# A change to a kernel

A Trainium2 kernel in raw Bass. Each change is traced through the code before it is run; then its result is given, and at the end why.

## The inputs

From the reference program:

~~~python
kernel_name = 'mk_seq_postln_d1_jaxref_r4_d4c86f'
_drawn_inputs = setup_inputs
def setup_inputs(seed: int=0):
    np.random.seed(seed)
    _w = jnp.asarray
    def _L0_attn_setup():
        import jax, jax.numpy as jnp
        import numpy as np
        B, T, D = (2, 512, 1024)
        H = 32
        HKV = 1
        HD = D // H
        key = jax.random.key(seed)
        ks = jax.random.split(key, 9)
        s = lambda fan_in: 1.0 / np.sqrt(fan_in)
        return {'x': jax.random.normal(ks[0], (B, T, D), dtype=jnp.float32), 'wq_w': jax.random.normal(ks[1], (H * HD, D), dtype=jnp.float32) * s(D), 'wq_b': jax.random.normal(ks[2], (H * HD,), dtype=jnp.float32) * 0.02, 'wk_w': jax.random.normal(ks[3], (HKV * HD, D), dtype=jnp.float32) * s(D), 'wk_b': jax.random.normal(ks[4], (HKV * HD,), dtype=jnp.float32) * 0.02, 'wv_w': jax.random.normal(ks[5], (HKV * HD, D), dtype=jnp.float32) * s(D), 'wv_b': jax.random.normal(ks[6], (HKV * HD,), dtype=jnp.float32) * 0.02, 'wo_w': jax.random.normal(ks[7], (D, H * HD), dtype=jnp.float32) * s(H * HD), 'wo_b': jax.random.normal(ks[8], (D,), dtype=jnp.float32) * 0.02}
    _L0_attn_in = _L0_attn_setup()
    def _L0_ffn_setup():
        import jax, jax.numpy as jnp
        import numpy as np
        FP8_MAX = 448.0
        EPS = 1e-12
        key = jax.random.key(seed)
        kx, kw = jax.random.split(key)
        x = jax.random.normal(kx, (8, 512, 1024), dtype=jnp.float32)
        weight = jax.random.normal(kw, (1024, 1024), dtype=jnp.float32) * 0.02
        return {'x': x, 'weight': weight}
    _L0_ffn_in = _L0_ffn_setup()
    _d = {'L0_attn_x': _L0_attn_in['x'], 'L0_attn_wq_w': _L0_attn_in['wq_w'], 'L0_attn_wq_b': _L0_attn_in['wq_b'], 'L0_attn_wk_w': _L0_attn_in['wk_w'], 'L0_attn_wk_b': _L0_attn_in['wk_b'], 'L0_attn_wv_w': _L0_attn_in['wv_w'], 'L0_attn_wv_b': _L0_attn_in['wv_b'], 'L0_attn_wo_w': _L0_attn_in['wo_w'], 'L0_attn_wo_b': _L0_attn_in['wo_b'], 'L0_ffn_weight': _L0_ffn_in['weight']}
    _x0 = _d['L0_attn_x']
    _d['L0_attn_x'] = jax.random.normal(jax.random.fold_in(jax.random.key(seed), 1), (2, 2048, 1024), dtype=_x0.dtype)
    del _x0
    return _d
def setup_inputs(seed=0):
    import zlib
    import numpy as np
    out = dict(_drawn_inputs(seed))
    spreads = {}
    factors = {'L0_attn_wq_b': 31.818, 'L0_attn_wk_b': 64.0, 'L0_attn_wo_b': 3.015}
    for name, (base, spread) in spreads.items():
        noise = np.random.default_rng([zlib.crc32(name.encode()), seed]).standard_normal(out[name].shape)
        drawn = base * np.exp(spread * noise) if base else spread * noise
        out[name] = jnp.asarray(drawn.astype(out[name].dtype))
    for name, factor in factors.items():
        out[name] = (out[name] * factor).astype(out[name].dtype)
    return out
~~~

## The kernel

This version passes the check below. Parts that the changes do not touch are left out, as marked.

~~~python
from contextlib import ExitStack
import concourse.bass as bass
from concourse import mybir
F32 = mybir.dt.float32
F32R = mybir.dt.float32r
BF16 = mybir.dt.bfloat16
I32 = mybir.dt.int32
ALU = mybir.AluOpType
ACT = mybir.ActivationFunctionType
AX = mybir.AxisListType
RMAX = bass.bass_isa.ReduceOp.max
P = 128
FP8_MAX = 448.0
SCALE_EPS = 1e-12
LN_EPS = 1e-5
EXP_SAFE = 60.0
MASKED = -3.0e38
def build(nc, x_t, x, w_qkv, b_qkv, w_o, b_o, w_f, out, B, T, H):
    D = x.shape[1]
    HD = D // H
    KT = D // P
    NB = 512
    TB = B * T // NB
    JB = T // NB
    QT = NB // P
    TT = T // P
    TILES = B * TT
    HG = P // HD
    G = H // HG
    MT = G + 1
    NH = D // 512
    SR = 3 * HD
    SM = SR + 2
    SCALE = float(HD) ** -0.5
    SAFE_NORMS = (EXP_SAFE / SCALE) ** 2
    SLOTS = QT
    TILES_KEPT = 4
    REPS = HD // HG
    FIXED = 4 + HG
    LN = 6
    LN2 = 6
    assert HG == 4 and NH == 2 and TB == KT and G == 2 * QT and JB % 2 == 0 and TT % 2 == 0 and TILES % 4 == 0
    q_hi_d = nc.dram_tensor("q_hi_d", (TB, H * HD, NB), F32).ap()
    q_lo_d = nc.dram_tensor("q_lo_d", (TB, H * HD, NB), F32).ap()
    max_d = nc.dram_tensor("max_d", (2, TB, H, NB), F32).ap()
    wf_sim_d = nc.dram_tensor("wf_sim_d", (P, KT, D), F32).ap()
    x1_d = nc.dram_tensor("x1_d", (TILES, P, D), F32).ap()
# ... lines 48 to 50 left out
    def sem(name):
        return ctx.enter_context(nc.semaphore(name))
    with ctx:
        def sb(name, shape, dt=F32, stack=ctx):
            return stack.enter_context(nc.sbuf_tensor(name, shape, dt))
# ... lines 56 to 58 left out
        small = sb("small", [P, 32])
# ... lines 60 to 90 left out
            xt_lo = (xt_lo0, xt_lo1)
            wo_stage = xt_raw[:].rearrange("p (s a) n -> p s (a n)", s=4)
        with ExitStack() as s:
            wo_hi = sb("wo_hi", [P, KT, D], F32R, s)
            bo_parts = sb("bo_parts", [P, D], F32R, s)
            wo_lo = sb("wo_lo", [P, KT, D], F32R, s)
            piece = sb("piece", [P, D], F32, s)
            q_st2 = sb("q_st2", [SM, 2 * HG, 2 * P], F32R, s)
            r_den = sb("r_den", [P, P], F32, s)
            share = sb("share", [P, P], F32R, s)
            s.enter_context(nc.sbuf_tensor("wo_stage_rest", [P, 2 * D - 2 * P], F32))
            q_st0 = sb("q_st0", [SM, 2 * HG, 2 * P], F32R, s)
            q_st1 = sb("q_st1", [SM, 2 * HG, 2 * P], F32R, s)
            acc = sb("acc", [P, 2, HG, NB], F32, s)
            keys = sb("keys", [SM, TB, NB], F32R, s)
            with ExitStack() as s_maxima:
                q_m = sb("q_m", [SR, 2, T], F32R, s_maxima)
                row_max = sb("row_max", [P, TT], F32, s_maxima)
                max_hi = sb("max_hi", [TT, P], F32R, s_maxima)
                max_lo = sb("max_lo", [TT, P], F32R, s_maxima)
            prob = sb("prob", [P, SLOTS, HG, NB], F32, s)
            att = sb("att", [P, TILES_KEPT, KT, P], F32, s)
            att_hi = sb("att_hi", [P, KT, P], F32R, s)
            att_lo = sb("att_lo", [P, KT, P], F32R, s)
            res = sb("res", [P, 2, D], F32, s)
            q_st = [t[:].rearrange("p h (c n) -> p (h c) n", n=P) for t in (q_st0, q_st1, q_st2)]
        with ExitStack() as s:
            wf_hi = sb("wf_hi", [P, KT, D], F32R, s)
            s.enter_context(nc.sbuf_tensor("bo_place", [P, D], F32))
            wf_lo = sb("wf_lo", [P, KT, D], F32R, s)
            s.enter_context(nc.sbuf_tensor("res_place", [P, D], F32))
            wf = sb("wf", [P, KT, D], F32, s)
# ... lines 123 to 129 left out
        bank = ctx.enter_context(nc.psum_tensor("bank", [P, 8, 512], F32))
        Y_BANK, DEN_BANK, KV_BANK = 7, 6, 6
# ... lines 132 to 141 left out
        qkv_done = sem("qkv_done")
# ... lines 143 to 171 left out
        wo_hi_cut, wo_cut = sem("wo_hi_cut"), sem("wo_cut")
        bo_in = sem("bo_in")
        fixed = sem("fixed")
        bo_cut = sem("bo_cut")
# ... lines 176 to 186 left out
        att_hi_cut = sem("att_hi_cut")
        att_cut = sem("att_cut")
        y_done = sem("y_done")
# ... lines 190 to 195 left out
        piece_in = sem("piece_in")
        piece_clip = sem("piece_clip")
        piece_sent = sem("piece_sent")
# ... lines 199 to 211 left out
        PAIR = 2 * (TT + 1)
# ... lines 213 to 224 left out
        STEPS = len(steps)
        BATCHES = STEPS // 2
        BATCHES_OVER = 5
        SLOTS_OVER = 2 * BATCHES_OVER
# ... lines 229 to 234 left out
        for n in range(len(groups)):
            moved_at.setdefault((begins[n] + lengths[n] - 1) // 2 * 2 + 3, []).append(n)
        last_group = {q: n for n, (q, u) in enumerate(groups)}
        def places(q):
            p, second = divmod(q, 2)
            if p < len(pairs) - 2:
                names = (21, 24, 30, 30, 32, 38, 38, 39, 44, 45) if second else (4, 6, 12, 12, 14, 20, 20, 22, 27, 28)
                base = (p + 1) * PAIR
            elif p == len(pairs) - 2:
                names = (17, 20, 24, 24, 26, 30, 30, 31, 34, 35) if second else (4, 6, 10, 10, 12, 16, 16, 18, 22, 23)
                base = (p + 1) * PAIR
            else:
                names = (39, 40, 40, 40, 40, 40, 40, 40, 41, 42) if second else (31, 34, 34, 34, 36, 36, 36, 37, 40, 41)
                base = p * PAIR
            return [base + at for at in names]
        def at_place(name):
            return {places(q)[name]: q for q in range(TILES)}
        SPLIT, HALF0, HALF0_END, SUM0, HALF1, HALF1_END, SUM1, DEVIATION, SCALE_ROW, LARGEST = range(10)
        split_at, sum0_at, sum1_at, deviation_at = at_place(SPLIT), at_place(SUM0), at_place(SUM1), at_place(DEVIATION)
        scale_at, largest_at = at_place(SCALE_ROW), at_place(LARGEST)
        fillers = {}
        for q in range(TILES):
            at = places(q)
            for half, first, last in ((0, at[HALF0], at[HALF0_END]), (1, at[HALF1], at[HALF1_END])):
                for place in range(first // 2, last // 2 + 1):
                    fillers.setdefault(place, []).append((q, half, place - first // 2, (last - first) // 2 + 1))
        PIECE_EVERY, PIECE_CLIP = 6, 4
        def tile_row(q):
            return tiles[q][0] * TT + tiles[q][1]
        def key_tile(s):
            n, t = steps[s]
            b, i = tiles[groups[n][0]]
            return b * TT + (i if t == 0 else t - 1)
        def attended(n):
            q, u = groups[n]
            return flat(att[:, q % TILES_KEPT, u * HG:(u + 1) * HG])
        def y_bank(q, half):
            return DEN_BANK if q == TILES - 1 and half == 1 else Y_BANK
        def wait_apart(eng, semaphore, value):
            eng.wait_ge(semaphore, value)
            eng.sem_inc(passed, 1)
        def one(ap):
            return ap.rearrange("p a n -> p (a n)")
        def flat(ap):
            return ap.rearrange("p k n -> p (k n)")
        block = ctx.enter_context(nc.Block())
        @block.sync
        def _(sp):
            sp.dma_start(bias[:], b_qkv).then_inc(b_in, 16)
            def load_w(m):
                if m >= 2:
                    sp.wait_ge(w_cut, m - 1)
                sp.dma_start(w_stage[:, m % 2], w_qkv[:, m]).then_inc(w_in[m % 2], 16)
# ... lines 288 to 292 left out
            for m in range(1, MT):
                load_w(m)
            sp.dma_start(wf_tile[:], w_f[:, 0]).then_inc(wf_tile_in, 16)
            with sp.Fori(1, TB) as tb:
                for half in range(2):
# ... lines 298 to 301 left out
                sp.wait_ge(wf_tile_read, tb + 1)
                sp.dma_start(wf_tile[:], one(w_f[:, bass.ds(tb, 1)])).then_inc(wf_tile_in, 16)
            sp.wait_ge(xt_cut, 2 * TB + 2)
            for k in range(4):
                sp.dma_start(wo_stage[:, k], w_o[:, k]).then_inc(wo_in[k], 16)
            sp.wait_ge(qkv_done, (TB + 1) * MT + 1)
            sp.dma_start(piece[:], b_o).then_inc(bo_in, 16)
            q_hi_h = q_hi_d.rearrange("t (h p) n -> t p h n", p=HD)
            q_lo_h = q_lo_d.rearrange("t (h p) n -> t p h n", p=HD)
            def part_of(n):
                q, u = groups[n]
                b, i = tiles[q]
                return b * JB + i // QT, slice(u * H // 2, (u + 1) * H // 2), slice(i % QT * P, (i % QT + 1) * P)
            def load_queries(n):
                tb, heads, cols = part_of(n)
                for rows, src in ((0, q_hi_h), (HD, q_lo_h), (2 * HD, q_hi_h)):
                    sp.dma_start(q_st[n % 3][rows:rows + HD].bitcast(F32), src[tb, :, heads, cols]).then_inc(q_in[n % 3], 16)
            def load_maxima(n):
                tb, heads, cols = part_of(n)
                sp.dma_start(q_st[n % 3][SR:SM].bitcast(F32), max_d[:, tb, heads, cols]).then_inc(q_in[n % 3], 16)
            for s in part_sent:
                sp.wait_ge(s, 32 * (JB * G // 2 + 1))
            sp.wait_ge(qkv_done, (TB + 1) * MT)
            load_queries(0)
            for k in range(4, KT):
                sp.wait_ge(wo_cut, k - 3)
                sp.dma_start(wo_stage[:, k % 4], w_o[:, k]).then_inc(wo_in[k % 4], 16)
            sp.wait_ge(zeros_sent, 32 * H * TB // P)
            sp.wait_ge(flag_ready, 1)
            sp.wait_ge(qkv_done, (TB + 2) * MT)
            sp.sem_inc(project_over, 1)
            needed = sp.value_load(flag[0:1, 0:1], min_val=0, max_val=1)
            with sp.If(needed == 1):
# ... lines 335 to 350 left out
                tb, heads, cols = part_of(0)
                sp.dma_start(q_st[0][SR:SM].bitcast(F32), max_d[:, tb, heads, cols]).then_inc(m_first, 16)
                sp.wait_ge(m_first, 16)
            sp.wait_ge(q_in[0], 48)
# ... lines 355 to 357 left out
            load_maxima(1)
            sp.wait_ge(wo_cut, KT)
            load_queries(2)
            load_maxima(2)
            sp.wait_ge(bo_cut, 2)
            for s in range(STEPS + SLOTS_OVER):
                if s < STEPS:
# ... lines 365 to 368 left out
                        load_maxima(n + 2)
                k, place = divmod(s, PIECE_EVERY)
                if k < KT:
                    if place == 0:
                        if k >= 1:
                            sp.wait_ge(piece_sent, 16 * k)
                        sp.dma_start(piece[:], w_f[:, k]).then_inc(piece_in, 16)
                    if place == PIECE_CLIP + 1:
                        sp.wait_ge(piece_clip, 2 * k + 2)
                        sp.dma_start(wf_sim_d[:, k], piece[:]).then_inc(piece_sent, 16)
                if s in split_at:
                    q = split_at[s]
                    if q >= 2:
                        sp.wait_ge(x1_sent[q % 2], 16 * (q // 2))
                        sp.wait_ge(measured, q - 1)
                    sp.dma_start(res[:, q % 2], x_tiles[tile_row(q)]).then_inc(res_in[q % 2], 16)
                if s - 1 in scale_at:
                    q = scale_at[s - 1]
                    sp.wait_ge(scaled, q + 1)
                    sp.dma_start(x1_d[tile_row(q)], res[:, q % 2]).then_inc(x1_sent[q % 2], 16)
            sp.wait_ge(spread_done, len(groups))
            sp.wait_ge(piece_sent, 16 * KT)
            for k in range(KT):
                sp.dma_start(wf[:, k], wf_sim_d[:, k]).then_inc(wf_in[k], 16)
            sp.wait_ge(x1_sent[1], 16 * 4)
            for r in range(4):
                sp.dma_start(x1[:, r], x1_d[r]).then_inc(x1_in[r], 16)
            for i in range(2):
                sp.wait_ge(x1_sent[i], 16 * (TILES // 2))
            with sp.Fori(1, TILES // 4) as i:
                for r in range(4):
                    sp.wait_ge(f_read, i * 4 + r + 1)
                    sp.dma_start(x1[:, r], x1_d[bass.ds(i * 4 + r, 1)].rearrange("a p d -> p (a d)")).then_inc(x1_in[r], 16)
            for i in range(2):
                sp.wait_ge(y_sent[i], 16 * (TILES // 2 + 1))
        @block.gpsimd
        def _(pool):
            pool.sem_inc(xt_cut, 2)
            nc.gpsimd.memset(ident[:], 0.0).then_inc(consts, 1)
            nc.gpsimd.memset(mask_bf[:], 0.0).then_inc(consts, 1)
            nc.gpsimd.memset(head_sum[:].bitcast(F32), 0.0).then_inc(consts, 1)
            nc.gpsimd.memset(zeros[:], 0.0).then_inc(consts, 1)
            nc.gpsimd.memset(exponent[:], -0.5).then_inc(consts, 1)
# ... lines 412 to 428 left out
            def inverse_deviation(moments, done, before):
                wait_apart(pool, done, before + (NH + 1))
                nc.gpsimd.tensor_scalar(moments[:, 1:2], moments[:, 1:2], LN_EPS, None, ALU.add).then_inc(done, 1)
                wait_apart(pool, done, before + (NH + 2))
                nc.gpsimd.tensor_tensor(moments[:, 2:3], moments[:, 1:2], exponent[:], ALU.pow).then_inc(done, 1)
            def shift_of(moments, done, before):
                wait_apart(pool, done, before + (NH + 3))
                nc.gpsimd.tensor_scalar(moments[:, 3:4], moments[:, 0:1], moments[:, 2:3], -1.0, ALU.mult, ALU.mult).then_inc(done, 1)
            def cut_x(i, r):
                tb = i * 2 + r
                wait_apart(pool, qkv_done, tb * MT + MT)
                if r == 1:
                    pool.wait_ge(w_cut, MT)
                for half in range(2):
                    k = slice(half * KT // 2, (half + 1) * KT // 2)
                    u = tb * 2 + half
                    wait_apart(pool, xt_in, u * 16 + 16)
                    nc.gpsimd.tensor_copy(xt_hi[:, r, k], xt_raw[:, k]).then_inc(xt_hi_cut, 1)
                    pool.wait_ge(xt_hi_cut, u + 1)
                    nc.gpsimd.tensor_tensor(xt_lo[r][:, k], xt_raw[:, k], xt_hi[:, r, k].bitcast(F32), ALU.subtract).then_inc(xt_cut, 1)
            cut_x(0, 1)
            with pool.Fori(1, TB // 2) as i:
                for r in range(2):
                    cut_x(i, r)
            for pair in range(TB // 2):
                blocks = slice(2 * pair, 2 * pair + 2)
                pool.wait_ge(k_sq, 2 * pair + 2)
                nc.gpsimd.tensor_copy(keys[0:SR, blocks], kv[0:SR, blocks]).then_inc(k_hi_cut, 1)
            nc.gpsimd.memset(keys[SR:SM].bitcast(F32), -1.0).then_inc(fixed, 1)
            nc.gpsimd.memset(q_st[0][SR:SM].bitcast(F32), 0.0).then_inc(q_zeroed, 1)
            pool.wait_ge(q_zeroed, 1)
            pool.wait_ge(fixed, FIXED)
            pool.wait_ge(bound_steps, 4)
            nc.gpsimd.partition_all_reduce(small[:, 3:6], small[:, 0:3], P, RMAX).then_inc(bound_all, 1)
            pool.wait_ge(wo_cut, KT)
            nc.gpsimd.memset(share[:].bitcast(F32), 2.0 / P).then_inc(fixed, 1)
            for s in range(STEPS + SLOTS_OVER):
                if s < STEPS and steps[s][1] == 0:
                    for p in range(2):
                        pool.wait_ge(p_done, 2 * s + p + 3)
                        tri = prob[:, s % SLOTS, 2 * p:2 * p + 2].rearrange("p g (a n) -> p (g a) n", n=P)
                        nc.gpsimd.affine_select(out=tri, in_=tri, compare_op=ALU.is_ge, fill=0.0, base=0,
                                                pattern=[[0, 2 * HG], [1, P]], channel_multiplier=-1).then_inc(masked, 1)
                if s in split_at:
                    q = split_at[s]
                    pool.wait_ge(att_hi_cut, q + 1)
                    nc.gpsimd.tensor_tensor(att_lo[:], att[:, q % TILES_KEPT], att_hi[:].bitcast(F32), ALU.subtract).then_inc(att_cut, 1)
                if s in deviation_at:
                    q = deviation_at[s]
                    inverse_deviation(moments[:, q % 2], ln1, q * LN)
                    shift_of(moments[:, q % 2], ln1, q * LN)
            pool.wait_ge(scale_steps, 1)
            nc.gpsimd.partition_all_reduce(small[:, 9:10], small[:, 8:9], P, RMAX).then_inc(g_all, 1)
            pool.wait_ge(scale_steps, 4)
            pool.wait_ge(sim_ready, 2)
            def clip(i, r):
                n = i * 4 + r
                pool.wait_ge(x1_in[r % 4], i * 16 + 16 * (r // 4 + 1))
                wait_apart(pool, t_done, n + 1)
                nc.gpsimd.tensor_scalar(x_sim[:, r % 2], x1[:, r % 4], small[:, 14:15], FP8_MAX, ALU.mult, ALU.min).then_inc(sim_ready, 1)
                wait_apart(pool, sim_ready, n * 2 + 1)
                nc.gpsimd.tensor_scalar(x_sim[:, r % 2], x_sim[:, r % 2], -FP8_MAX, None, ALU.max).then_inc(sim_ready, 1)
            clip(0, 1)
            with pool.Fori(0, TILES // 4 - 1) as i:
# ... lines 493 to 501 left out
        def _(act):
# ... lines 503 to 519 left out
            def send(tb, m):
                act.wait_ge(lo_cut, tb * G + (m + 3))
                rows = slice(m * P, (m + 1) * P)
                act.dma_start(q_hi_d[bass.ds(tb, 1), rows].rearrange("a p n -> p (a n)"), part_hi[:, m % 2].bitcast(F32)).then_inc(part_sent[m % 2], 16)
                act.dma_start(q_lo_d[bass.ds(tb, 1), rows].rearrange("a p n -> p (a n)"), part_lo[:, m % 2].bitcast(F32)).then_inc(part_sent[m % 2], 16)
            def add_bias(tb, m, at):
                act.wait_ge(qkv_done, tb * MT + (at + 1 + 2 * MT))
                if m == G:
                    nc.scalar.activation(one(kv[:, bass.ds(tb, 1)]), bank[:, KV_BANK], ACT.Identity, bias=bias[:, m:m + 1]).then_inc(raw_ready, 1)
                else:
                    u = tb * G + m
                    act.wait_ge(lo_cut, u + 1)
                    nc.scalar.activation(raw[:, m % 2], bank[:, m % 2], ACT.Identity, bias=bias[:, m:m + 1]).then_inc(raw_ready, 1)
                    act.wait_ge(norm_done, u + 1)
                    nc.scalar.activation(sq[:, m % 2], bank[:, m % 2], ACT.Square, bias=bias[:, m:m + 1]).then_inc(sq_ready, 1)
# ... lines 535 to 539 left out
            def square_keys(tb):
                act.wait_ge(centred, tb // JB + 1)
                if tb >= 2:
                    act.wait_ge(k_norm_done, tb - 1)
                nc.scalar.activation(k_square[0:HD, tb % 2], kv[0:HD, tb], ACT.Square).then_inc(k_sq, 1)
            def upper_wo(k):
                act.wait_ge(wo_in[k % 4], 16 * (k // 4 + 1))
                nc.scalar.activation(wo_hi[:, k], wo_stage[:, k % 4], ACT.Copy).then_inc(wo_hi_cut, 1)
            add_bias(TB - 1, G, 0)
            for m in range(G):
# ... lines 550 to 560 left out
            with act.If(needed == 1):
                act.sem_inc(m_sent, 32 * JB)
                with act.Fori(0, B) as b:
                    with act.Fori(0, H) as h:
                        act.wait_ge(m_lo_cut, b * H + h + 2)
                        for c, part in ((0, max_hi), (1, max_lo)):
                            for j in range(JB):
                                act.dma_start(max_d[c].rearrange("t h (q p) -> (t h) q p", p=P)[bass.ds(b * (JB * H) + j * H + h, 1)].rearrange("a q p -> (a q) p"),
                                              part[j * QT:(j + 1) * QT].bitcast(F32)).then_inc(m_sent, 16)
            act.wait_ge(bo_in, 16)
            nc.scalar.activation(bo_parts[:], piece[:], ACT.Copy).then_inc(bo_cut, 1)
            for s in range(STEPS + SLOTS_OVER):
                if s < STEPS:
                    act.wait_ge(pv_done, s + 1)
                    act.wait_ge(acc_done, s + 1)
                    for p in range(2):
                        act.wait_ge(s_done, 2 * s + p + 2)
                        nc.scalar.activation(prob[:, s % SLOTS, 2 * p:2 * p + 2], bank[:, 2 * p:2 * p + 2], ACT.Exp, scale=SCALE).then_inc(p_done, 1)
                for n in moved_at.get(s, []):
# ... lines 580 to 584 left out
                    if q >= TILES_KEPT:
                        act.wait_ge(att_cut, q - TILES_KEPT + 1)
                    nc.scalar.activation(attended(n), bank[:, 4 + n % 2], ACT.Copy).then_inc(pv_moved, 1)
                if s in split_at:
                    q = split_at[s]
                    act.wait_ge(att_ready, last_group[q] + 3)
                    act.wait_ge(y_done, 2 * q)
                    nc.scalar.activation(att_hi[:], att[:, q % TILES_KEPT], ACT.Copy).then_inc(att_hi_cut, 1)
                if s in scale_at:
                    q = scale_at[s]
                    act.wait_ge(ln1, q * LN + LN)
                    nc.scalar.activation(res[:, q % 2], res[:, q % 2], ACT.Identity, bias=moments[:, q % 2, 3:4], scale=moments[:, q % 2, 2:3]).then_inc(scaled, 1)
            act.wait_ge(y_done, 2 * TILES)
            for k in range(KT):
                act.wait_ge(wf_in[k], 16)
                nc.scalar.activation(wf_hi[:, k], wf[:, k], ACT.Copy).then_inc(wf_hi_cut, 1)
            def upper(r, n):
                act.wait_ge(t_done, n + 3)
                act.wait_ge(f_done, n + 1)
                nc.scalar.activation(xs_hi[:, r % 2].rearrange("p k n -> p (k n)"),
                                     bank[:, 2 * (r % 2):2 * (r % 2) + 2].rearrange("p k n -> p (k n)"), ACT.Copy).then_inc(t_hi, 1)
            def store(r, n):
                act.wait_ge(ln2, n * LN2 + 6)
                act.dma_start(out_tiles[bass.ds(n, 1)].rearrange("a p d -> p (a d)"), y2[:, r % 2]).then_inc(y_sent[r % 2], 16)
# ... lines 609 to 619 left out
        def _(dve):
            def moments_of(z, stats, moments, done, before):
                for h in range(NH):
                    nc.vector.bn_stats(stats[:, h], z[:, h * 512:(h + 1) * 512]).then_inc(done, 1)
                wait_apart(dve, done, before + NH)
                nc.vector.bn_aggr(moments[:, 0:2], stats[:]).then_inc(done, 1)
            def normalise(z, moments, done, before):
                dve.wait_ge(done, before + (NH + 3))
                nc.vector.tensor_scalar(z, z, moments[:, 0:1], moments[:, 2:3], ALU.subtract, ALU.mult).then_inc(done, 1)
# ... lines 629 to 635 left out
            def lower_x(half):
                k = slice(half * KT // 2, (half + 1) * KT // 2)
                dve.wait_ge(xt_hi_cut, half + 1)
                nc.vector.tensor_tensor(xt_lo[0][:, k], xt_raw[:, k], xt_hi[:, 0, k].bitcast(F32), ALU.subtract).then_inc(xt_cut, 1)
# ... lines 640 to 647 left out
            def norm(tb, m):
                dve.wait_ge(norm_done, tb * G + (m + 3))
                nc.vector.reduce_max(norms[:, bass.ds(tb, 1), m:m + 1].rearrange("p a b -> p (a b)"), bank[:, 2 + m % 2], AX.X).then_inc(norm_read, 1)
            def cut_queries(tb, m, at):
                u = tb * G + m
                dve.wait_ge(raw_ready, tb * MT + (at + 3))
                dve.wait_ge(part_sent[m % 2], tb * (16 * G) + 32 * (m // 2 + 1))
                nc.vector.tensor_copy(part_hi[:, m % 2], raw[:, m % 2]).then_inc(hi_cut, 1)
                dve.wait_ge(hi_cut, u + 1)
                nc.vector.tensor_tensor(part_lo[:, m % 2], raw[:, m % 2], part_hi[:, m % 2].bitcast(F32), ALU.subtract).then_inc(lo_cut, 1)
                if m >= 1:
                    norm(tb, m - 1)
                if m == 1:
                    dve.wait_ge(wf_tile_in, tb * 16 + 16)
                    nc.vector.tensor_reduce(amax_w[:, bass.ds(tb, 1)], wf_tile[:], AX.X, ALU.max, apply_absolute_value=True).then_inc(wf_tile_read, 1)
            def sum_keys(tb, at):
                dve.wait_ge(raw_ready, tb * MT + (at + 3))
                nc.vector.reduce_sum(centre_part[0:SR, bass.ds(tb, 1)], one(kv[0:SR, bass.ds(tb, 1)]), AX.X).then_inc(k_summed, 1)
# ... lines 666 to 670 left out
            def centre_keys(b):
                keys = kv[0:SR, b * JB:(b + 1) * JB]
                dve.wait_ge(k_summed, TB + 2 * b)
                nc.vector.reduce_sum(centre[0:SR, b:b + 1], centre_part[0:SR, b * JB:(b + 1) * JB], AX.X).then_inc(k_summed, 1)
                dve.wait_ge(k_summed, TB + 2 * b + 1)
                nc.vector.tensor_scalar(centre[0:SR, b:b + 1], centre[0:SR, b:b + 1], 1.0 / T, None, ALU.mult).then_inc(k_summed, 1)
                dve.wait_ge(k_summed, TB + 2 * b + 2)
                nc.vector.tensor_scalar(keys, keys, centre[0:SR, b:b + 1], None, ALU.subtract).then_inc(centred, 1)
            def lower_keys(pair):
                blocks = slice(2 * pair, 2 * pair + 2)
                dve.wait_ge(k_hi_cut, pair + 1)
                nc.vector.tensor_tensor(keys[2 * HD:SR, blocks], kv[2 * HD:SR, blocks], keys[2 * HD:SR, blocks].bitcast(F32), ALU.subtract).then_inc(k_lo_cut, 1)
            def key_norm(tb):
                dve.wait_ge(k_norm_done, tb + 1)
                nc.vector.reduce_max(norms[:, tb, G:MT], bank[:, 6 + tb % 2], AX.X).then_inc(k_norm_read, 1)
            def lower_wo(k):
                dve.wait_ge(wo_hi_cut, k + 1)
                nc.vector.tensor_tensor(wo_lo[:, k], wo_stage[:, k % 4], wo_hi[:, k].bitcast(F32), ALU.subtract).then_inc(wo_cut, 1)
# ... lines 689 to 725 left out
            with dve.If(needed == 1):
# ... lines 727 to 729 left out
                with dve.Fori(0, B) as b:
                    with dve.Fori(0, H) as h:
# ... lines 732 to 739 left out
                        dve.wait_ge(m_hi_cut, n + 1)
                        nc.vector.tensor_tensor(max_lo[:], bank[0:TT, 0, 0:P], max_hi[:].bitcast(F32), ALU.subtract).then_inc(m_lo_cut, 1)
            def invert(n):
                dve.wait_ge(den_done, n + 3)
                nc.vector.reciprocal(r_den[:], bank[:, DEN_BANK, 0:P]).then_inc(den_read, 1)
            def normalise_group(n):
                dve.wait_ge(spread_done, n + 1)
                dve.wait_ge(pv_moved, n + 3)
                nc.vector.tensor_tensor(attended(n), attended(n), bank[:, DEN_BANK], ALU.mult).then_inc(att_ready, 1)
            def add_residual(q, half):
                cols = slice(half * 512, (half + 1) * 512)
                dve.wait_ge(y_done, 2 * q + half + 1)
                dve.wait_ge(res_in[q % 2], 16 * (q // 2 + 1))
                nc.vector.tensor_tensor(res[:, q % 2, cols], bank[:, y_bank(q, half)], res[:, q % 2, cols], ALU.add).then_inc(y_read, 1)
            dve.wait_ge(bo_cut, 1)
            nc.vector.tensor_tensor(bo_parts[P // 2:P], piece[P // 2:P], bo_parts[P // 2:P].bitcast(F32), ALU.subtract).then_inc(bo_cut, 1)
            for s in range(STEPS + SLOTS_OVER):
                if s < STEPS:
                    n, t = steps[s]
                    new = prob[:, s % SLOTS]
                    if t <= 1:
                        dve.wait_ge(den_done, n + 1)
# ... lines 762 to 773 left out
                    invert(group_of_den[s // 2])
                if s % 2 == 0 and s // 2 - 1 in group_of_den:
                    normalise_group(group_of_den[s // 2 - 1])
                k, place = divmod(s, PIECE_EVERY)
                if k < KT and place == PIECE_CLIP:
                    dve.wait_ge(piece_in, 16 * (k + 1))
                    nc.vector.tensor_scalar(piece[:], piece[:], small[:, 15:16], FP8_MAX, ALU.mult, ALU.min).then_inc(piece_clip, 1)
                    dve.wait_ge(piece_clip, 2 * k + 1)
                    nc.vector.tensor_scalar(piece[:], piece[:], -FP8_MAX, None, ALU.max).then_inc(piece_clip, 1)
                if s in sum0_at:
                    add_residual(sum0_at[s], 0)
                if s in sum1_at:
                    q = sum1_at[s]
                    add_residual(q, 1)
                    dve.wait_ge(y_read, 2 * q + 2)
                    moments_of(res[:, q % 2], stats[:, q % 2], moments[:, q % 2], ln1, q * LN)
                if s in largest_at:
                    q = largest_at[s]
                    dve.wait_ge(scaled, q + 1)
                    nc.vector.tensor_reduce(amax_x[:, q:q + 1], res[:, q % 2], AX.X, ALU.max, apply_absolute_value=True).then_inc(measured, 1)
            dve.wait_ge(measured, TILES)
            nc.vector.tensor_reduce(small[:, 8:9], amax_x[:], AX.X, ALU.max).then_inc(scale_steps, 1)
            dve.wait_ge(g_all, 1)
            nc.vector.tensor_scalar(small[:, 12:13], small[:, 9:10], SCALE_EPS, None, ALU.max).then_inc(scale_steps, 1)
            dve.wait_ge(scale_steps, 2)
            nc.vector.reciprocal(small[:, 16:17], small[:, 12:13]).then_inc(scale_steps, 1)
            dve.wait_ge(scale_steps, 3)
            nc.vector.tensor_scalar(small[:, 14:15], small[:, 16:17], FP8_MAX, None, ALU.mult).then_inc(scale_steps, 1)
            dve.wait_ge(scale_steps, 4)
            dve.wait_ge(x1_in[0], 16)
            nc.vector.tensor_scalar(x_sim[:, 0], x1[:, 0], small[:, 14:15], FP8_MAX, ALU.mult, ALU.min).then_inc(sim_ready, 1)
            dve.wait_ge(sim_ready, 1)
            nc.vector.tensor_scalar(x_sim[:, 0], x_sim[:, 0], -FP8_MAX, None, ALU.max).then_inc(sim_ready, 1)
            nc.vector.tensor_tensor(small[:, 18:19], small[:, 14:15], small[:, 15:16], ALU.mult).then_inc(scale_steps, 1)
            dve.wait_ge(scale_steps, 5)
            nc.vector.reciprocal(small[:, 19:20], small[:, 18:19]).then_inc(scale_steps, 1)
            def lower_wf(k):
                dve.wait_ge(wf_hi_cut, k + 1)
                nc.vector.tensor_tensor(wf_lo[:, k], wf[:, k], wf_hi[:, k].bitcast(F32), ALU.subtract).then_inc(wf_cut, 1)
            def lower(r, n):
                dve.wait_ge(t_hi, n + 1)
                dve.wait_ge(f_done, n + 1)
                nc.vector.tensor_tensor(xs_lo[:, r % 2].rearrange("p k n -> p (k n)"),
                                        bank[:, 2 * (r % 2):2 * (r % 2) + 2].rearrange("p k n -> p (k n)"),
                                        xs_hi[:, r % 2].rearrange("p k n -> p (k n)").bitcast(F32), ALU.subtract).then_inc(t_lo, 1)
            def finish(i, r, n):
                s = r % 2
                z = y2[:, s]
                dve.wait_ge(f_done, n + 3)
                dve.wait_ge(y_sent[s], i * 32 + 16 * (r // 2 + 1))
                nc.vector.scalar_tensor_tensor(out=z, in0=bank[:, 4 + 2 * s:4 + 2 * s + NH].rearrange("p a n -> p (a n)"), scalar=small[:, 19:20],
                                               in1=x1[:, r], op0=ALU.mult, op1=ALU.add).then_inc(f_read, 1)
                dve.wait_ge(f_read, n + 5)
                moments_of(z, stats2[:, s], moments2[:, s], ln2, n * LN2)
                normalise(z, moments2[:, s], ln2, n * LN2)
# ... lines 829 to 843 left out
        def _(pe):
            THREE = ((0, 0), (1, 0), (0, 1))
# ... lines 846 to 853 left out
            def norm(tb, m):
                pe.wait_ge(sq_ready, tb * G + (m + 3))
                pe.wait_ge(norm_read, tb * G + (m + 1))
                nc.tensor.matmul(bank[:, 2 + m % 2], head_sum[:], sq[:, m % 2], start=True, stop=True).then_inc(norm_done, 1)
# ... lines 858 to 871 left out
            def project_block(tb, r):
                for m in range(MT):
                    project(tb, r, m)
                    if m >= 1:
                        norm(tb, m - 1)
# ... lines 877 to 880 left out
            def turn_values():
                pe.wait_ge(raw_ready, (TB - 1) * MT + 3)
                for tt in range(TILES):
                    tb, q = tt // QT, tt % QT
                    last = nc.tensor.transpose(bank[:, 4 + tt // (TILES // 2), tt % (TILES // 2) * HD:(tt % (TILES // 2) + 1) * HD],
                                               kv[SR:P, tb, q * P:(q + 1) * P], ident[SR:P, SR:P])
                last.then_inc(v_turned, 1)
            def key_norm(tb):
                pe.wait_ge(k_sq, tb + 1)
                if tb >= 2:
                    pe.wait_ge(k_norm_read, tb - 1)
                nc.tensor.matmul(bank[:, 6 + tb % 2], head_sum[0:HD, :], k_square[0:HD, tb % 2], start=True, stop=True).then_inc(k_norm_done, 1)
# ... lines 893 to 905 left out
            with pe.If(needed == 1):
                pe.sem_inc(m_turned, 2)
                with pe.Fori(0, B) as b:
                    with pe.Fori(0, H // 2) as hp:
                        for r in range(2):
                            n = b * H + r + hp * 2
                            pe.wait_ge(m_q_in[r], b * (48 * H // 2) + hp * 48 + 48)
                            for q in range(TT):
# ... lines 914 to 917 left out
                                for c in range(q // 4 + 1):
# ... lines 919 to 922 left out
                                    if own:
                                        last = nc.tensor.matmul(dst[:, width - P:width], ident_bf[:], mask_bf[:], start=False, stop=True)
                                last.then_inc(m_s_done, 1)
                            pe.wait_ge(m_s_read, n * TT + (TT + 2))
                            nc.tensor.transpose(bank[0:TT, 0, 0:P], row_max[:], ident[:]).then_inc(m_turned, 1)
            pe.wait_ge(fixed, FIXED + 1)
            pe.wait_ge(k_lo_cut, TB // 2)
            pe.wait_ge(v_copied, 1)
            def half_projection(q, half, part, parts):
# ... lines 932 to 934 left out
                if part == 0:
                    pe.wait_ge(wo_cut, KT)
                    pe.wait_ge(bo_cut, 2)
                    pe.wait_ge(att_cut, q + 1)
                    if y_bank(q, half) == Y_BANK:
                        pe.wait_ge(y_read, 2 * q + half)
                    else:
                        pe.wait_ge(att_ready, len(groups) + 2)
                    nc.tensor.matmul(dst, share[:], bo_parts[:, cols], start=True, stop=False, skip_group_check=True)
                for at in range(len(todo) * part // parts, len(todo) * (part + 1) // parts):
                    k, a, c = todo[at]
                    last = nc.tensor.matmul(dst, (att_hi, att_lo)[a][:, k], (wo_hi, wo_lo)[c][:, k, cols],
                                            start=False, stop=(at == len(todo) - 1), skip_group_check=True)
                if part == parts - 1:
                    last.then_inc(y_done, 1)
            def scores(s):
                n, t = steps[s]
                if t == 0:
                    pe.wait_ge(q_in[n % 3], 64 * (n // 3 + 1))
                queries = q_st[n % 3].rearrange("p (a g) n -> p a g n", g=HG)
                k = key_tile(s)
                for p in range(2):
                    pe.wait_ge(p_done, 2 * s + p + 1)
                    for g in (2 * p, 2 * p + 1):
                        last = nc.tensor.matmul(bank[:, g].rearrange("p (a n) -> p a n", n=P), keys[:, k // QT, k % QT * P:(k % QT + 1) * P], queries[:, :, g], start=True, stop=True)
                    last.then_inc(s_done, 1)
            def weigh_values(s):
                n, t = steps[s]
                if t == 0:
                    pe.wait_ge(pv_moved, n + 1)
                    pe.wait_ge(masked, 2 * n + 2)
                pe.wait_ge(p_done, 2 * s + 4)
                k = key_tile(s)
                for g in range(HG):
                    last = nc.tensor.matmul(bank[g * HD:(g + 1) * HD, 4 + n % 2], v_t[:, k // QT, k % QT], prob[:, s % SLOTS, g],
                                            start=(t == 0), stop=(t == lengths[n] - 1), skip_group_check=True)
                last.then_inc(pv_done, 1)
            def denominators(n):
                pe.wait_ge(att_ready, n + 2)
                pe.wait_ge(acc_done, begins[n] + lengths[n] + SLOTS)
                for g in range(HG):
                    for c in range(QT):
                        last = nc.tensor.matmul(bank[c * HD:(c + 1) * HD, DEN_BANK, 0:P], head_col[:, g], acc[:, n % 2, g, c * P:(c + 1) * P],
                                                start=(g == 0), stop=(g == HG - 1), skip_group_check=True)
                last.then_inc(den_done, 1)
            def spread_out(n):
                pe.wait_ge(den_read, n + 1)
                for c in range(QT):
                    last = nc.tensor.matmul(bank[:, DEN_BANK, c * P:(c + 1) * P], spread[:, c], r_den[:], start=True, stop=True)
                last.then_inc(spread_done, 1)
            def between(u):
                if u in group_of_den:
                    denominators(group_of_den[u])
                if u - 1 in group_of_den:
                    spread_out(group_of_den[u - 1])
                for q, half, part, parts in fillers.get(u, []):
                    half_projection(q, half, part, parts)
# ... lines 992 to 1002 left out
            def turn(r, n):
                pe.wait_ge(sim_ready, n * 2 + 2)
                pe.wait_ge(t_lo, n + 1)
                for k in range(KT):
                    last = nc.tensor.transpose(bank[:, 2 * (r % 2) + k // 4, (k % 4) * P:(k % 4 + 1) * P], x_sim[:, r % 2, k * P:(k + 1) * P], ident[:])
                last.then_inc(t_done, 1)
            def product(r, n):
                pe.wait_ge(t_lo, n + 3)
                pe.wait_ge(f_read, n + 3)
                for h in range(NH):
                    cols = slice(h * 512, (h + 1) * 512)
                    for k in range(KT):
                        pe.wait_ge(wf_cut, k + 1)
                        for a, c in THREE:
                            last = nc.tensor.matmul(bank[:, 4 + 2 * (r % 2) + h], (xs_hi, xs_lo)[a][:, r % 2, k], (wf_hi, wf_lo)[c][:, k, cols],
                                                    start=(k == 0 and a == c == 0), stop=(k == KT - 1 and c == 1))
                last.then_inc(f_done, 1)
# ... lines 1020 to 1031 left out
HEADS = 32
def kernel(L0_attn_x, L0_attn_wq_w, L0_attn_wq_b, L0_attn_wk_w, L0_attn_wk_b, L0_attn_wv_w, L0_attn_wv_b,
# ... lines 1034 to 1038 left out
    B, T, D = x.shape
    kt = D // P
    def by_partition(w):
        return np.ascontiguousarray(w.reshape(kt, P, -1).transpose(1, 0, 2))
# ... lines 1043 to 1056 left out
    aps = {n: nc.dram_tensor(n, a.shape, mybir.dt.from_np(a.dtype), kind="ExternalInput").ap() for n, a in arrays.items()}
    out = nc.dram_tensor("out", (B * T, D), F32, kind="ExternalOutput").ap()
# ... lines 1059 to 1062 left out
~~~

## The check

Each version is built for the chip and then run in the instruction-level simulator with its race detector on. The run must end, and the outputs must be finite and agree with the reference within bounds. A version can fail by a data race, a semaphore race, a deadlock, NaN or inf, wrong values, a read of memory that it has not written, or a refusal by the build. The simulator fills memory that was never written with NaN and refuses most reads of bytes that still belong to an earlier tile. The race detector takes semaphore waits and drains, with what follows from them, as order. Queue order serves between TensorE's matmuls and transposes, except in the row-tile case below; on another engine it does not order a compute instruction's write after an earlier compute instruction's read, whatever the distance. It also counts as data races, when nothing orders them, two engines on one PSUM bank and 32-partition quadrant, reads included; two matmuls from different row tiles of one tiling mode into one bank and quadrant; and two Pool instructions in which different Q7 cores both read or both write the same 16 partitions, the cores being counted from each operand's start partition. A wait on an engine's compute instruction covers its earlier compute instructions. Most reads of SBUF or PSUM bytes last written under another tensor's name are refused, padding included.

## Change 1, to the kernel above

~~~diff
--- before.py
+++ after.py
@@ -94,11 +94,12 @@
             wo_hi = sb("wo_hi", [P, KT, D], F32R, s)
             bo_parts = sb("bo_parts", [P, D], F32R, s)
             wo_lo = sb("wo_lo", [P, KT, D], F32R, s)
-            piece = sb("piece", [P, D], F32, s)
-            q_st2 = sb("q_st2", [SM, 2 * HG, 2 * P], F32R, s)
             r_den = sb("r_den", [P, P], F32, s)
             share = sb("share", [P, P], F32R, s)
-            s.enter_context(nc.sbuf_tensor("wo_stage_rest", [P, 2 * D - 2 * P], F32))
+            s.enter_context(nc.sbuf_tensor("w_lo_rest", [P, D - 2 * P], F32))
+            att_hi0 = sb("att_hi0", [P, KT, P], F32R, s)
+            att_lo0 = sb("att_lo0", [P, KT, P], F32R, s)
+            q_st2 = sb("q_st2", [SM, 2 * HG, 2 * P], F32R, s)
             q_st0 = sb("q_st0", [SM, 2 * HG, 2 * P], F32R, s)
             q_st1 = sb("q_st1", [SM, 2 * HG, 2 * P], F32R, s)
             acc = sb("acc", [P, 2, HG, NB], F32, s)
@@ -110,9 +111,11 @@
                 max_lo = sb("max_lo", [TT, P], F32R, s_maxima)
             prob = sb("prob", [P, SLOTS, HG, NB], F32, s)
             att = sb("att", [P, TILES_KEPT, KT, P], F32, s)
-            att_hi = sb("att_hi", [P, KT, P], F32R, s)
-            att_lo = sb("att_lo", [P, KT, P], F32R, s)
+            att_hi1 = sb("att_hi1", [P, KT, P], F32R, s)
+            att_lo1 = sb("att_lo1", [P, KT, P], F32R, s)
             res = sb("res", [P, 2, D], F32, s)
+            piece = res[:, 1]
+            att_hi, att_lo = (att_hi0, att_hi1), (att_lo0, att_lo1)
             q_st = [t[:].rearrange("p h (c n) -> p (h c) n", n=P) for t in (q_st0, q_st1, q_st2)]
         with ExitStack() as s:
             wf_hi = sb("wf_hi", [P, KT, D], F32R, s)
@@ -238,10 +241,10 @@
         def places(q):
             p, second = divmod(q, 2)
             if p < len(pairs) - 2:
-                names = (21, 24, 30, 30, 32, 38, 38, 39, 44, 45) if second else (4, 6, 12, 12, 14, 20, 20, 22, 27, 28)
+                names = (13, 22, 28, 28, 30, 38, 38, 39, 44, 45) if second else (4, 6, 12, 12, 14, 20, 20, 22, 27, 28)
                 base = (p + 1) * PAIR
             elif p == len(pairs) - 2:
-                names = (17, 20, 24, 24, 26, 30, 30, 31, 34, 35) if second else (4, 6, 10, 10, 12, 16, 16, 18, 22, 23)
+                names = (11, 18, 22, 22, 24, 30, 30, 31, 34, 35) if second else (4, 6, 10, 10, 12, 16, 16, 18, 22, 23)
                 base = (p + 1) * PAIR
             else:
                 names = (39, 40, 40, 40, 40, 40, 40, 40, 41, 42) if second else (31, 34, 34, 34, 36, 36, 36, 37, 40, 41)
@@ -305,7 +308,7 @@
             for k in range(4):
                 sp.dma_start(wo_stage[:, k], w_o[:, k]).then_inc(wo_in[k], 16)
             sp.wait_ge(qkv_done, (TB + 1) * MT + 1)
-            sp.dma_start(piece[:], b_o).then_inc(bo_in, 16)
+            sp.dma_start(piece, b_o).then_inc(bo_in, 16)
             q_hi_h = q_hi_d.rearrange("t (h p) n -> t p h n", p=HD)
             q_lo_h = q_lo_d.rearrange("t (h p) n -> t p h n", p=HD)
             def part_of(n):
@@ -372,15 +375,17 @@
                     if place == 0:
                         if k >= 1:
                             sp.wait_ge(piece_sent, 16 * k)
-                        sp.dma_start(piece[:], w_f[:, k]).then_inc(piece_in, 16)
+                        sp.dma_start(piece, w_f[:, k]).then_inc(piece_in, 16)
                     if place == PIECE_CLIP + 1:
                         sp.wait_ge(piece_clip, 2 * k + 2)
-                        sp.dma_start(wf_sim_d[:, k], piece[:]).then_inc(piece_sent, 16)
+                        sp.dma_start(wf_sim_d[:, k], piece).then_inc(piece_sent, 16)
                 if s in split_at:
                     q = split_at[s]
                     if q >= 2:
                         sp.wait_ge(x1_sent[q % 2], 16 * (q // 2))
                         sp.wait_ge(measured, q - 1)
+                    if q == 1:
+                        sp.wait_ge(piece_sent, 16 * KT)
                     sp.dma_start(res[:, q % 2], x_tiles[tile_row(q)]).then_inc(res_in[q % 2], 16)
                 if s - 1 in scale_at:
                     q = scale_at[s - 1]
@@ -460,7 +465,7 @@
             pool.wait_ge(fixed, FIXED)
             pool.wait_ge(bound_steps, 4)
             nc.gpsimd.partition_all_reduce(small[:, 3:6], small[:, 0:3], P, RMAX).then_inc(bound_all, 1)
-            pool.wait_ge(wo_cut, KT)
+            pool.wait_ge(qkv_done, (TB + 2) * MT)
             nc.gpsimd.memset(share[:].bitcast(F32), 2.0 / P).then_inc(fixed, 1)
             for s in range(STEPS + SLOTS_OVER):
                 if s < STEPS and steps[s][1] == 0:
@@ -472,7 +477,7 @@
                 if s in split_at:
                     q = split_at[s]
                     pool.wait_ge(att_hi_cut, q + 1)
-                    nc.gpsimd.tensor_tensor(att_lo[:], att[:, q % TILES_KEPT], att_hi[:].bitcast(F32), ALU.subtract).then_inc(att_cut, 1)
+                    nc.gpsimd.tensor_tensor(att_lo[q % 2][:], att[:, q % TILES_KEPT], att_hi[q % 2][:].bitcast(F32), ALU.subtract).then_inc(att_cut, 1)
                 if s in deviation_at:
                     q = deviation_at[s]
                     inverse_deviation(moments[:, q % 2], ln1, q * LN)
@@ -568,7 +573,7 @@
                                 act.dma_start(max_d[c].rearrange("t h (q p) -> (t h) q p", p=P)[bass.ds(b * (JB * H) + j * H + h, 1)].rearrange("a q p -> (a q) p"),
                                               part[j * QT:(j + 1) * QT].bitcast(F32)).then_inc(m_sent, 16)
             act.wait_ge(bo_in, 16)
-            nc.scalar.activation(bo_parts[:], piece[:], ACT.Copy).then_inc(bo_cut, 1)
+            nc.scalar.activation(bo_parts[:], piece, ACT.Copy).then_inc(bo_cut, 1)
             for s in range(STEPS + SLOTS_OVER):
                 if s < STEPS:
                     act.wait_ge(pv_done, s + 1)
@@ -588,8 +593,8 @@
                 if s in split_at:
                     q = split_at[s]
                     act.wait_ge(att_ready, last_group[q] + 3)
-                    act.wait_ge(y_done, 2 * q)
-                    nc.scalar.activation(att_hi[:], att[:, q % TILES_KEPT], ACT.Copy).then_inc(att_hi_cut, 1)
+                    act.wait_ge(y_done, max(2 * q - 2, 0))
+                    nc.scalar.activation(att_hi[q % 2][:], att[:, q % TILES_KEPT], ACT.Copy).then_inc(att_hi_cut, 1)
                 if s in scale_at:
                     q = scale_at[s]
                     act.wait_ge(ln1, q * LN + LN)
@@ -752,7 +757,7 @@
                 dve.wait_ge(res_in[q % 2], 16 * (q // 2 + 1))
                 nc.vector.tensor_tensor(res[:, q % 2, cols], bank[:, y_bank(q, half)], res[:, q % 2, cols], ALU.add).then_inc(y_read, 1)
             dve.wait_ge(bo_cut, 1)
-            nc.vector.tensor_tensor(bo_parts[P // 2:P], piece[P // 2:P], bo_parts[P // 2:P].bitcast(F32), ALU.subtract).then_inc(bo_cut, 1)
+            nc.vector.tensor_tensor(bo_parts[P // 2:P], res[P // 2:P, 1], bo_parts[P // 2:P].bitcast(F32), ALU.subtract).then_inc(bo_cut, 1)
             for s in range(STEPS + SLOTS_OVER):
                 if s < STEPS:
                     n, t = steps[s]
@@ -777,9 +782,9 @@
                 k, place = divmod(s, PIECE_EVERY)
                 if k < KT and place == PIECE_CLIP:
                     dve.wait_ge(piece_in, 16 * (k + 1))
-                    nc.vector.tensor_scalar(piece[:], piece[:], small[:, 15:16], FP8_MAX, ALU.mult, ALU.min).then_inc(piece_clip, 1)
+                    nc.vector.tensor_scalar(piece, piece, small[:, 15:16], FP8_MAX, ALU.mult, ALU.min).then_inc(piece_clip, 1)
                     dve.wait_ge(piece_clip, 2 * k + 1)
-                    nc.vector.tensor_scalar(piece[:], piece[:], -FP8_MAX, None, ALU.max).then_inc(piece_clip, 1)
+                    nc.vector.tensor_scalar(piece, piece, -FP8_MAX, None, ALU.max).then_inc(piece_clip, 1)
                 if s in sum0_at:
                     add_residual(sum0_at[s], 0)
                 if s in sum1_at:
@@ -943,7 +948,7 @@
                     nc.tensor.matmul(dst, share[:], bo_parts[:, cols], start=True, stop=False, skip_group_check=True)
                 for at in range(len(todo) * part // parts, len(todo) * (part + 1) // parts):
                     k, a, c = todo[at]
-                    last = nc.tensor.matmul(dst, (att_hi, att_lo)[a][:, k], (wo_hi, wo_lo)[c][:, k, cols],
+                    last = nc.tensor.matmul(dst, (att_hi, att_lo)[a][q % 2][:, k], (wo_hi, wo_lo)[c][:, k, cols],
                                             start=False, stop=(at == len(todo) - 1), skip_group_check=True)
                 if part == parts - 1:
                     last.then_inc(y_done, 1)
~~~

### Trace

**Step 1. The hunks in order.**
- Layout, first hunk: `piece` goes. `r_den`, `share`, `w_lo_rest`, `att_hi0`, `att_lo0` and `q_st2` now follow `wo_lo`.
- Layout, second hunk: `att_hi`/`att_lo` become `att_hi1`/`att_lo1`. `piece = res[:, 1]`, and the att pairs become tuples.
- `places`: the odd tiles' steps move in the first two branches (split 21→13 and 17→11, with the halves earlier).
- SP: the bias, load and store DMAs use the new `piece`. Tile 1's `res` load gains a `piece_sent` wait.
- Pool: `share` waits on `qkv_done`, and `att_lo` is indexed by `q % 2`.
- ACT: the bias copy reads the new `piece`. `att_hi` is indexed by `q % 2`, and the `y_done` wait is relaxed to `max(2 * q - 2, 0)`.
- DVE: the bias cut reads `res[P // 2:P, 1]`, and the clips use `piece`.
- PE: `half_projection` indexes the att pair by `q % 2`.

**Step 2. Sizes.** B=2, T=2048, D=1024 and H=32 give KT=8, QT=4, TT=16, TILES=32, HG=4, G=8, MT=9, TB=8 and PAIR=2*(16+1)=34. Tiles 0..31 make p run 0..15. The last branch, with base p*PAIR=510, is p=15, and the second branch is p=14 with base 15*34=510.

Between `wo_lo` and `q_st0` the old layout had 4+8+0.5+0.5+7 = 20 KiB. The new one has 0.5+0.5+3+4+4+8 = 20 KiB. Everything from `q_st0` on keeps its address, so the total is unchanged.

**Step 3. Does `att_hi0`, `att_lo0` or `q_st2` land on live stage bytes?** With `wo_hi` at 0, `q_st2` through the old rest filled 72-88 KiB, the size of the 16 KiB `wo_stage`. The new `att_hi0`, `att_lo0` and `q_st2` fill the same 72-88. `load_queries(2)` stays behind `sp.wait_ge(wo_cut, KT)`. The first `att_hi[0]` write waits on `att_ready`, which DVE raises in its main loop, after the `lower_wo` work it queued earlier. That closes this overlap as far as the printed layout shows.

**Step 4. `share` at 68.5-69 KiB.** The name `w_lo_rest` and the sizes point to the last 4 KiB of the projection's low weights. The memset now waits for `qkv_done` at (TB+2)*MT, the value SP also takes as the end of all projections. PE still waits `fixed, FIXED + 1` before scores, and the memset remains the increment that completes that count. `r_den` is first written by `invert`, later still.

**Step 5. `piece` inside `res[:, 1]`.** SP writes it after `qkv_done >= (TB+1)*MT+1`, while the last block's projections continue. Whether a projection-phase tensor lies at 196-200 KiB depends on the left-out lines 60-90, so this stays open without a guess.

The shape [P, 1024] suits every use. DVE reads partitions 64..127 on both SBUF inputs, so they start in the same quadrant. ACT's copy is covered by `bo_cut` 1 before DVE, and SP waits `bo_cut` 2 before the first `w_f` load.

**Step 6. Do the last piece and tile 1's residual collide?** Piece k is stored at s=6k+5, so k=7 is stored at s=47. Tile 1 has p=0 and base 34, so its split is also at s=34+13=47. In SP's body the piece block comes before `if s in split_at`. The store is therefore issued first, and `sp.wait_ge(piece_sent, 16 * KT)` waits for its 128. It can be met, and it orders the store's read before the new DMA write.

**Step 7. The doubled att buffers.** For tile q, ACT waits `y_done >= 2q-2`, meaning tiles 0..q-2 have both halves done. Buffer q%2 was last read by tile q-2. For q=0 and q=1 the value is 0, and the buffers are fresh. Pool's read of the old `att_hi` precedes `att_cut`, which PE waited on before raising that `y_done`. The relaxed wait is exact.

Does the later `wf` load overwrite `att_hi0` at 72 KiB while tile 30 is projected? SP first leaves its loop. There it waits `scaled >= 32` at s=552, which follows `ln1` of tile 31 and so both of that tile's halves. Those increments follow every earlier TensorE projection, so the overwrite is ordered.

**Step 8. The Y bank with the new places.** In the first branch the even tile's half 1 ends at place 20//2=10, with its sum at s=20. The odd tile's half 0 occupies 22//2=11 to 14, with its sum at 28. Its half 1 occupies 15 to 19, with its sum at 38. The next even tile begins at 40//2=20. The filler ranges do not overlap, and `y_read` guards each start.

**Step 9. Residual reuse in the first branch.** Take q=3, base 68, split at s=81. SP waits `x1_sent[1] >= 16*(3//2)=16`, which is tile 1's store. Tile 1's scale is at 34+44=78, so SP issues that store at s=79, before 81. `measured >= 2` includes tile 1's measurement, at DVE step 34+45=79. Both can be met. Tile 27 (p=13, base 476) splits at 489 and waits for tile 25's store. Tile 25's scale is at 442+44=486, so the store goes out at 487, before the split.

**Step 10. Residual reuse at the branch change.** Is the same margin left for tile 29? It has p=14, base 510 and the new split 11, hence s=521. The wait is `sp.wait_ge(x1_sent[q % 2], 16 * (q // 2))` = `x1_sent[1] >= 16*14 = 224`.

Fourteen stores of odd tiles are needed: 1, 3, ..., 27. Tile 27 takes the first branch, since 13 < 14, so its scale is at 476+44=520. SP sends it under `if s - 1 in scale_at`, at s=521.

Both fall in the same iteration. The printed body runs `if s in split_at:` with its waits first, and only afterwards `if s - 1 in scale_at:` with the `x1_d` store. On reaching the wait, SP has issued the stores of odd tiles 1..25, thirteen of them, so `x1_sent[1]` is 208.

**Step 11. Could another increment supply the missing 16?** The only printed increment of `x1_sent` is that SP store. A starting credit would conflict with the closing `sp.wait_ge(x1_sent[i], 16 * (TILES // 2))`, which would then pass before all 16 stores, and with `16 * (q // 2)` for q=2, which is exactly one store. With no credit, SP waits for a store that stands later in its own stream. The former split at 510+17=527 came six iterations after the store.

**Step 12. Weighing.** The stall in step 10 does not depend on timing: 208 never reaches 224. SP stops, tile 29's residual never arrives, and DVE stops at its `res_in` wait, followed by the engines behind it. The one earlier doubt is the unseen tenant under `res[:, 1]` when the bias arrives. It is only possible, while the stall is certain from printed lines. The forecast is a hang at s=521.

Verdict before the run: it deadlocks (chance of passing: 4 in 100).

### Result

The version deadlocked.

~~~text
DeadlockException: Deadlock detected!
simulate(): machine quiescent with 48 timeline(s) still parked — deadlock:
  core 0 I-1491: parked on SemWait { wait: SyncWait { sync_type: semaphore, id: 158, ant_name: Some("p_done"), wait_mode: sem_ge_imm, wait_value: Some(1075), wait_reg: None }, receive_overhead_ns: 35 }
  core 0 I-19579: parked on SemWait { wait: SyncWait { sync_type: semaphore, id: 170, ant_name: Some("y_read"), wait_mode: sem_ge_imm, wait_value: Some(59), wait_reg: None }, receive_overhead_ns: 29 }
[cut]
~~~

## Trying a fix

Step 10 found it. The `y_read` 59 is PE's wait before tile 29's half 1, starved by the missing residual; `p_done` 1075 is likely Pool's mask wait at s=536. The message is cut before SP. Split 11 must follow tile 27's store; 13 restores the first branch's margin.

~~~diff
--- before.py
+++ after.py
@@ -245,5 +245,5 @@
                 base = (p + 1) * PAIR
             elif p == len(pairs) - 2:
-                names = (11, 18, 22, 22, 24, 30, 30, 31, 34, 35) if second else (4, 6, 10, 10, 12, 16, 16, 18, 22, 23)
+                names = (13, 18, 22, 22, 24, 30, 30, 31, 34, 35) if second else (4, 6, 10, 10, 12, 16, 16, 18, 22, 23)
                 base = (p + 1) * PAIR
             else:
~~~

Tile 29 now splits at s=523, two iterations after SP issues tile 27's store at 521, so `x1_sent[1]` can reach 224; tile 27 is measured at 521. The projection still starts at 528, after the cuts. Tiles 30 and 31 wait for stores issued at 533 and 545, before splits 541 and 549. The remaining risk is an unseen projection tensor that may lie under `res[:, 1]`; it weighs less than the closed fault. Chance of passing: 82 in 100.

The patched version passed the check.

The pass confirms that split 13 lets tile 27's store go out before the wait of tile 29, and the check raises nothing against the bias under `res[:, 1]`; the patched version was not run on a chip. The patch cures the fault and gives up two steps of tile 29's earlier split, from 11 to 13 against the former 17. Placing SP's `if s - 1 in scale_at:` block above `if s in split_at:` would likely serve too; that was not tried.

## Why change 1 failed

The rule comes from the code: one engine's stream cannot pass a wait whose increment stands later in it. Before the change only the distance between two table entries kept tile 29's wait behind the store it counts; no semaphore did. A chip would hang as well (not run), since the debugging page of the Trainium skill lists unsatisfiable semaphore waits as a cause of hangs.

The trace in hindsight. Step 10 decided it, and it holds. Steps 2, 9 and 10 take `len(pairs)` as 16 from left-out lines, and step 11 relies on the printed increments of `x1_sent` alone; the results bear both out. In step 7, `if s - 1 in scale_at` makes SP wait `scaled >= 32` at s=552, where s=551 is ACT's step for that scale. Its argument stands, since s=552 is still inside SP's loop and so before the `wf` load. Step 5 left open what lies under `res[:, 1]` when the bias arrives. The patched version keeps that placement and passes, so the simulator has no objection to it.

To carry over. When a place table moves a step that waits on a DMA issued by the same engine, recompute the step of that DMA within each table branch and at every switch between branches, and where both fall in one iteration compare their order in the loop body.
